# A change to a kernel

A Trainium2 kernel in raw Bass. Each change is traced through the code before it is run; then its result is given, and at the end why.

## The inputs

The reference program's inputs, by name, type and shape:

~~~text
L0_attn_x: float32 [1, 2048, 128]
L0_attn_Wk: float32 [128, 128]
L0_attn_bk: float32 [128]
L0_attn_Wv: float32 [128, 128]
L0_attn_bv: float32 [128]
L0_attn_ln_g: float32 [128]
L0_attn_ln_b: float32 [128]
L0_attn_Wo: float32 [128, 128]
L0_attn_bo: float32 [128]
L0_ffn_Wqkv: float32 [6, 128, 3072]
L0_ffn_q_scale: float32 [6, 64]
L0_ffn_k_scale: float32 [6, 64]
L0_ffn_Wo: float32 [6, 1024, 128]
L0_ffn_ln_g: float32 [6, 128]
L0_ffn_ln_b: float32 [6, 128]
L0_ffn_W1: float32 [6, 128, 682]
L0_ffn_b1: float32 [6, 682]
L0_ffn_W2: float32 [6, 341, 128]
L0_ffn_b2: float32 [6, 128]
L0_c: float32 [1, 128]
L0_wmod: float32 [128, 768]
~~~

## The kernel

This version passes the check below. Parts that the changes do not touch are left out, as marked.

~~~python
import numpy as np
import concourse.bass as bass
from concourse import mybir
from contextlib import ExitStack
F32 = mybir.dt.float32
BF16 = mybir.dt.bfloat16
I32 = mybir.dt.int32
ALU = mybir.AluOpType
ACT = mybir.ActivationFunctionType
AX = mybir.AxisListType.X
N, D = 2048, 128
P = 128
NT = N // P
LAYERS, H, DH, W = 6, 16, 64, 32
HP = H // 2
NW = P // W
INNER = H * DH
DI = 341
CH = 512
NC_ = N // CH
NQ = N * D // (P * 4)
PARTS = [(0, NT - CH // P), (NT - CH // P, NT)]
KT = [128, 128, DI - 256]
LN_EPS = 1e-5
NORM_GUARD = 1e-24
MASKED = -1e30
RSQRT_MAGIC = 0x5F3759DF
C_ID, C_TRI, C_ONE, C_AVG, C_CEN, C_MASK, C_MASK0 = 0, 128, 256, 384, 512, 640, 704
C_KS, C_RSQ, C_EPS, C_END = 768, 769, 785, 786
R_BKV, R_G, R_B, R_BO, R_END = 0, 256, 384, 512, 640
L_G, L_B, L_B2, L_BA, L_BG, L_END = 0, 1, 2, 3, 6, 9
GATE_BANK, A_BANK, Y_BANK = 4, 5, 3
CENTRE_BANK, STD_BANK, STAT_BANK = [1, 4, 5, 1], [4, 6, 7, 2], 1
STAT_ROW, STAT_BIAS = 128, 16
QK_BANK, V_BANK = [0, 1, 6, 7], [2, 3]
AD_SILU, AD_MOD, AD_XC1, AD_H, AD_KV, AD_PRE, AD_XC2, AD_N, AD_XC3, AD_H2, C_OUT = 4, 18, 21, 37, 40, 97, 129, 145, 152, 168, 170
AA_EXPC, AA_SQ1, AA_HT, AA_KSQ, AA_MEM, AA_SQ2, AA_NT, AA_SQ3, A_XT = range(1, 10)
A_MOD, A_T1, A_KV, A_CUM, A_T2, A_WO, A_T3, C_T = range(1, 9)
FREE = 1
NEWTON = 3
NORM_LINKS = 1 + 2 + 3 * NEWTON
PERM = [[0, 1, 2, 3], [1, 0, 3, 2], [2, 3, 0, 1], [3, 2, 1, 0]]
SIGN = [[1, 1, 1, 1], [-1, 1, -1, 1], [-1, 1, 1, -1], [-1, -1, 1, 1]]
def program(nc, x_d, cst_d, row_d, c_d, wmod_d, wkv_d, woa_d, tab_d, scl_d, wqkv_d, wo_d, w1_d, w2_d, prm_d,
            out_d):
    ctx = ExitStack()
    with ctx:
        def sb(name, shape, dt=F32):
            return ctx.enter_context(nc.sbuf_tensor(name, shape, dt))
        def sem(name):
            return ctx.enter_context(nc.semaphore(name))
# ... lines 52 to 69 left out
        tr = sb("tr", [P, 4, 2, 512])
        t1, t2 = (tr[:, 2 * j:2 * j + 2, :, :].rearrange("p a b n -> p (a b n)") for j in range(2))
        u = sb("u", [P, 2 * INNER])
        ss = sb("ss", [P, 2 * H])
# ... lines 74 to 86 left out
        oT = od[:, INNER:2 * INNER].rearrange("p (k n) -> p k n", n=P)
        fg = sb("fg", [P, 3, CH])
        st, st2, st3 = (fg[:, j, :] for j in range(3))
        fxn = sb("fxn", [P, NC_, CH])
        fvar, frs, fra = (sb(n, [P, NT]) for n in ("fvar", "frs", "fra"))
        frow = sb("frow", [P, 2, P])
# ... lines 93 to 96 left out
        ps = ctx.enter_context(nc.psum_tensor("ps", [P, 8, 512], F32))
        v_scr = nc.dram_tensor("v_scratch", [W + N, 2 * HP * DH], F32, kind="Internal").ap()
        in_x, in_cst, in_vec, in_wa = sem("in_x"), sem("in_cst"), sem("in_vec"), sem("in_wa")
        in_tab, in_prm, zero_row = sem("in_tab"), sem("in_prm"), sem("zero_row")
        in_wqkv, in_wo, in_w12 = sem("in_wqkv"), sem("in_wo"), sem("in_w12")
# ... lines 102 to 104 left out
        v_stored, v_frames = sem("v_stored"), sem("v_frames")
        squared, rotated, added, sq_summed, link = sem("squared"), sem("rotated"), sem("added"), sem("sq_summed"), sem("link")
        q_normed, k_normed, q_trans, k_trans = sem("q_normed"), sem("k_normed"), sem("q_trans"), sem("k_trans")
        q_evac, k_evac, k_carried = sem("q_evac"), sem("k_evac"), sem("k_carried")
        scored, max_ready, shifted, exp_done = sem("scored"), sem("max_ready"), sem("shifted"), sem("exp_done")
        sum_ready, rsum_ready = sem("sum_ready"), sem("rsum_ready")
        p_trans, p_evac, av_done, o_normed = sem("p_trans"), sem("p_evac"), sem("av_done"), sem("o_normed")
        o_trans, o_evac, y_done, x_added = sem("o_trans"), sem("o_evac"), sem("y_done"), sem("x_added")
        f_xs, f_cen, f_sq, f_var, f_cp = sem("f_xs"), sem("f_cen"), sem("f_sq"), sem("f_var"), sem("f_cp")
        f_link, f_bsum, f_bias, f_rows, f_rowcopy = sem("f_link"), sem("f_bsum"), sem("f_bias"), sem("f_rows"), sem("f_rowcopy")
        f_std, f_bc, f_xn, f_prm = sem("f_std"), sem("f_bc"), sem("f_xn"), sem("f_prm")
        f_gate, f_a, f_gelu, f_ag, f_y, f_x = sem("f_gate"), sem("f_a"), sem("f_gelu"), sem("f_ag"), sem("f_y"), sem("f_x")
        out_done = sem("out_done")
        ident = cst[:, C_ID:C_ID + P]
        block = ctx.enter_context(nc.Block())
        fxs = sq[:, 0:N].rearrange("p (c n) -> p c n", n=CH)
        fsq = t1[:, 0:N].rearrange("p (c n) -> p c n", n=CH)
        avg = cst[:, C_AVG:C_AVG + 1]
        cen = cst[:, C_CEN:C_CEN + P]
        @block.sync
        def _(sp):
# ... lines 126 to 143 left out
            def load_attention(L):
                rows, n_proj, n_y = (snap(x) for x in (L * P, L * (6 * NT) + FREE, L * NT + FREE))
                sp.wait_ge(proj_done, n_proj)
                sp.dma_start(wbuf[:, :], wqkv_d[bass.ds(rows, P), :]).then_inc(in_wqkv, 16)
                sp.wait_ge(y_done, n_y)
                sp.dma_start(wo[:, :, :], wo_d[bass.ds(rows, P), :].rearrange("p (k d) -> p k d", d=D)).then_inc(in_wo, 16)
            def load_ffn(L):
                rows, n_f = snap(L * P), snap(L * NC_ + FREE)
                sp.wait_ge(f_y, n_f)
                sp.dma_start(w1[:, :], w1_d[bass.ds(rows, P), :]).then_inc(in_w12, 16)
                sp.dma_start(w2[:, :, :], w2_d[bass.ds(rows, P), :].rearrange("p (k d) -> p k d", d=D)).then_inc(in_w12, 16)
            def move_v(t, g):
                even, odd, n_v, n_fr, n_st, n_av = (snap(x) for x in (t * P, t * P + W, g * 2 + 2 + FREE, g * 64 + FREE, g * 16 + 16 + FREE, g + FREE))
                sp.wait_ge(v_frames, n_fr)
                sp.wait_ge(v_evac, n_v)
                sp.dma_start(v_scr[bass.ds(odd, P), :], vs[:, :, :].rearrange("p a n -> p (a n)")).then_inc(v_stored, 16)
                sp.wait_ge(av_done, n_av)
                sp.wait_ge(v_stored, n_st)
                for a in range(2):
                    for w, first in enumerate((even, odd)):
                        src = v_scr[bass.ds(first, P), a * HP * DH:(a + 1) * HP * DH]
                        sp.dma_start(vf[DH * a:DH * a + DH, a, w:NW:2, :],
                                     src.rearrange("(w p) n -> p w n", p=2 * W)).then_inc(v_frames, 16)
            load_attention(0)
            sp.wait_ge(a_pe, A_WO)
            def layer(L):
                move_v(0, L * NT)
                load_ffn(L)
                with sp.Fori(1, NT) as t:
                    move_v(t, L * NT + t)
# ... lines 174 to 183 left out
        def _(pool):
# ... lines 185 to 191 left out
            def finish_qk(g):
# ... lines 193 to 195 left out
                for j in range(2):
                    pool.wait_ge(rotated, g * 4 + 2 * j + 2 + FREE)
                    for x in range(2):
                        lo, hi = slice(32 * x, 32 * x + 32), slice(32 - 32 * x, 64 - 32 * x)
                        pool.tensor_tensor(uh[:, j, :, :, lo], th[:, j, :, 0, :, lo], th[:, j, :, 1, :, hi], ALU.add).then_inc(added, 1)
                pool.wait_ge(link, g * NORM_LINKS + NORM_LINKS)
                for j, done in enumerate((q_normed, k_normed)):
                    pool.wait_ge(added, g * 4 + 2 * j + 2 + FREE)
                    x = u[:, j * INNER:(j + 1) * INNER].rearrange("p (h d) -> p h d", d=DH)
                    pool.tensor_tensor(x, x, rn[:, j * H:(j + 1) * H].unsqueeze(2).broadcast_to([P, H, DH]), ALU.mult).then_inc(done, 1)
            pool.wait_ge(in_tab, 32)
            def first_tiles(L):
                pool.wait_ge(rotated, L * (4 * NT) + FREE)
                pool.tensor_tensor(tabl[:, :, :], tab[:, :, :],
                                   scl[:, bass.ds(L, 1), :].broadcast_to([P, NT, 4 * DH]), ALU.mult).then_inc(tabs_ready, 1)
                finish_qk(L * NT)
                finish_qk(L * NT + 1)
# ... lines 213 to 220 left out
        def _(act):
            step = [0]
            def did(ins, sem_=a_act):
                step[0] += 1
                ins.then_inc(sem_, 1)
                return step[0]
            act.wait_ge(in_vec, 48)
            assert did(act.activation(st[:, 1:2], st[:, 0:1], ACT.Exp, scale=-1.0)) == AA_EXPC
            act.wait_ge(a_dve, AD_XC1)
            assert did(act.activation(tok(t2), tok(t1), ACT.Square)) == AA_SQ1
            act.wait_ge(a_pe, A_T1)
            assert did(act.activation(u[:, 0:N], ps[:, 0:4, :].rearrange("p b n -> p (b n)"), ACT.Copy)) == AA_HT
            act.wait_ge(a_dve, AD_KV)
            assert did(act.activation(sq[:, 0:N], t1[:, 0:N], ACT.Square)) == AA_KSQ
            act.wait_ge(a_pe, A_CUM)
            assert did(act.activation(t2[:, 0:N], ps[:, 0:4, :].rearrange("p b n -> p (b n)"), ACT.Copy)) == AA_MEM
            act.wait_ge(a_dve, AD_XC2)
            assert did(act.activation(tok(t2), tok(u), ACT.Square)) == AA_SQ2
            act.wait_ge(a_pe, A_T2)
            assert did(act.activation(t1[:, 0:N], ps[:, 4:8, :].rearrange("p b n -> p (b n)"), ACT.Copy)) == AA_NT
            act.wait_ge(a_dve, AD_XC3)
            assert did(act.activation(tok(t2), tok(t1), ACT.Square)) == AA_SQ3
            act.wait_ge(a_pe, A_T3)
            act.wait_ge(cleared, 3)
            assert did(act.activation(xT[:, 1:1 + N], ps[:, 4:8, :].rearrange("p b n -> p (b n)"), ACT.Copy)) == A_XT
            def evac_v(g):
                act.wait_ge(v_stored, g * 16 + FREE)
                for a in range(2):
                    act.wait_ge(proj_done, g * 6 + a + 5 + FREE)
                    act.activation(vs[:, a, :], ps[:, V_BANK[a], :], ACT.Copy).then_inc(v_evac, 1)
            def squares(g, chunks):
                act.wait_ge(sq_summed, g + FREE)
                for c in chunks:
                    act.wait_ge(proj_done, g * 6 + c + 1 + FREE)
                    act.activation(sq[:, c * 512:c * 512 + 512], ps[:, QK_BANK[c], :], ACT.Square).then_inc(squared, 1)
            def probabilities(g):
                act.wait_ge(shifted, g + 1 + FREE)
                act.activation(pr[:, :, :], pr[:, :, :], ACT.Exp, scale=8.0).then_inc(exp_done, 1)
            def evac_p(g):
                act.wait_ge(av_done, g + FREE)
                for b in range(2):
                    act.wait_ge(p_trans, g * 2 + b + 1 + FREE)
                    act.activation(pT[:, 4 * b:4 * b + 4, :], bank(2 + b), ACT.Copy).then_inc(p_evac, 1)
            def evac_q(g):
                act.wait_ge(scored, g + FREE)
                act.activation(kT[:, :, :, 0:W], kT[:, :, :, P:P + W], ACT.Copy, scale=cst[:, C_KS:C_KS + 1]).then_inc(k_carried, 1)
                for b in range(2):
                    act.wait_ge(q_trans, g * 2 + b + 1)
                    act.activation(qT[:, 4 * b:4 * b + 4, :], bank(2 + b), ACT.Copy).then_inc(q_evac, 1)
            def evac_k(g, b):
                act.wait_ge(k_carried, g + 1)
                act.wait_ge(k_trans, g * 2 + b + 1 + FREE)
                for a in range(2):
                    r = slice(DH * a, DH * a + DH)
                    act.activation(kT[r, a, 4 * b:4 * b + 4, W:W + P], bank(b)[r], ACT.Copy).then_inc(k_evac, 1)
            def evac_o(g):
                act.wait_ge(y_done, g + FREE)
                for b in range(2):
                    act.wait_ge(o_trans, g * 2 + b + 1 + FREE)
                    act.activation(oT[:, 4 * b:4 * b + 4, :], bank(2 + b), ACT.Copy).then_inc(o_evac, 1)
            def bank(b):
                return ps[:, b, :].rearrange("p (a n) -> p a n", n=P)
            def centred(L, c):
                act.wait_ge(f_cen, L * NC_ + c + 1)
                act.wait_ge(f_prm, L + 1)
                act.activation(fxn[:, c, :], ps[:, CENTRE_BANK[c], :], ACT.Copy, scale=pl[:, L_G:L_G + 1]).then_inc(f_cp, 1)
                act.activation(fsq[:, c, :], ps[:, CENTRE_BANK[c], :], ACT.Square).then_inc(f_sq, 1)
            def gates(L, c):
                act.wait_ge(f_bias, L * 2 + 2)
                act.wait_ge(f_ag, L * (3 * NC_) + 3 * c + FREE)
                act.wait_ge(f_y, L * NC_ + c + FREE)
                for k in range(3):
                    act.wait_ge(f_gate, L * (3 * NC_) + 3 * c + k + 1)
                    act.activation(fg[0:KT[k], k, :], ps[0:KT[k], GATE_BANK, :], ACT.Gelu,
                                   bias=b1[0:KT[k], 1, k:k + 1]).then_inc(f_gelu, 1)
            def layer(L, more):
                with act.Fori(0, NT - 2) as t:
                    g = L * NT + t
                    squares(g + 2, (0, 1))
                    probabilities(g)
                    squares(g + 2, (2, 3))
                    evac_v(g + 2)
                    evac_p(g)
                    evac_q(g + 1)
                    evac_k(g + 1, 0)
                    evac_o(g)
                    evac_k(g + 1, 1)
                g = L * NT + NT - 1
                probabilities(g - 1)
                evac_p(g - 1)
                evac_q(g)
                evac_k(g, 0)
                evac_o(g - 1)
                evac_k(g, 1)
                centred(L, 0)
                probabilities(g)
                centred(L, 1)
                evac_p(g)
                centred(L, 2)
                evac_o(g)
                centred(L, 3)
                n = (L + 1) * NT
                gates(L, 0)
                gates(L, 1)
                if more:
                    squares(n, range(4))
                    evac_v(n)
                gates(L, 2)
                if more:
                    squares(n + 1, range(4))
                    evac_v(n + 1)
                gates(L, 3)
                if more:
                    evac_q(n)
                    evac_k(n, 0)
                    evac_k(n, 1)
            for t in range(2):
                squares(t, range(4))
                evac_v(t)
            evac_q(0)
            evac_k(0, 0)
            evac_k(0, 1)
            with act.Fori(0, LAYERS - 1) as L:
                layer(L, True)
            layer(LAYERS - 1, False)
        @block.tensor
        def _(pe):
            step = [0]
            def did(ins):
                step[0] += 1
                ins.then_inc(a_pe, 1)
                return step[0]
            def tile(b, t):
                return ps[:, b + t // 4, (t % 4) * P:(t % 4) * P + P]
            pe.wait_ge(a_dve, AD_SILU)
            for j in range(2):
                mm = pe.matmul(ps[:, 6 + j, 0:384], st2[:, 0:P], wo[:, 3 * j:3 * j + 3, :], start=True, stop=True)
            assert did(mm) == A_MOD
            pe.wait_ge(a_dve, AD_H)
            for t in range(NT):
                mm = pe.transpose(tile(0, t), tok(sq)[:, t, :], ident)
            assert did(mm) == A_T1
            pe.wait_ge(a_act, AA_HT)
            pe.wait_ge(a_dve, AD_MOD)
            pe.wait_ge(in_wa, 32)
            for t in range(NT):
                mm = pe.matmul(ps[:, t // 2, (t % 2) * 256:(t % 2) * 256 + 256], u[:, t * P:t * P + P], w1[:, 0:256], start=True, stop=True)
            assert did(mm) == A_KV
            pe.wait_ge(a_dve, AD_PRE)
            for t in range(NT):
                mm = pe.matmul(tile(0, t), cst[:, C_TRI:C_TRI + P], tok(u)[:, t, :], start=True, stop=(t == 0))
                if t:
                    mm = pe.matmul(tile(0, t), cst[:, C_ONE:C_ONE + P], pre[:, t, :], start=False, stop=True)
            assert did(mm) == A_CUM
            pe.wait_ge(a_dve, AD_N)
            for t in range(NT):
                mm = pe.transpose(tile(4, t), tok(u)[:, t, :], ident)
            assert did(mm) == A_T2
            pe.wait_ge(a_act, AA_NT)
            for t in range(NT):
                mm = pe.matmul(tile(0, t), t1[:, t * P:t * P + P], w1[:, 256:384], start=True, stop=True)
            assert did(mm) == A_WO
            pe.wait_ge(a_dve, AD_H2)
            for t in range(NT):
                mm = pe.transpose(tile(4, t), tok(t1)[:, t, :], ident)
            assert did(mm) == A_T3
            def project(g, before, chunks, ffn_x):
                if 0 in chunks:
                    pe.wait_ge(xs_ready, g * 2 + 2)
                    pe.wait_ge(x_added, before + FREE)
                    pe.wait_ge(rotated, g * 4 + FREE)
                for c in chunks:
                    if c == 2:
                        pe.wait_ge(o_normed, before + FREE)
                    if c == 4:
                        pe.wait_ge(v_evac, g * 2 + FREE)
                    if c == 5:
                        pe.wait_ge(f_x, ffn_x + FREE)
                    pe.matmul(ps[:, (QK_BANK + V_BANK)[c], :], xs[:, :], wbuf[:, c * 512:c * 512 + 512],
                              start=True, stop=True).then_inc(proj_done, 1)
            def transpose4(bk, src, b, done):
                for j in range(4):
                    mm = pe.transpose(ps[:, bk, j * P:j * P + P], src[:, (4 * b + j) * P:(4 * b + j + 1) * P], ident)
                mm.then_inc(done, 1)
            def transpose_qk(g, projected):
                pe.wait_ge(q_normed, g + 1)
                pe.wait_ge(v_evac, projected * 2 + FREE)
                for b in range(2):
                    transpose4(2 + b, u[:, 0:INNER], b, q_trans)
                pe.wait_ge(k_normed, g + 1 + FREE)
                pe.wait_ge(rotated, projected * 4 - 2 + FREE)
                for b in range(2):
                    transpose4(b, u[:, INNER:2 * INNER], b, k_trans)
            def scores(g, m):
                pe.wait_ge(k_evac, g * 4 + 4)
                pe.wait_ge(q_evac, g * 2 + 2)
                pe.wait_ge(shifted, g + FREE)
                for b in range(2):
                    bk = ps[:, 4 + b, :]
                    pe.matmul(bk, identb[:, :], maskb[:, m, :, :].rearrange("p h n -> p (h n)"), start=True, stop=True)
                    for j in range(4):
                        hp = 4 * b + j
                        for w in range(NW):
                            last = pe.matmul(ps[W * w:W * w + W, 4 + b, j * P:j * P + P], qT[:, hp, W * w:W * w + W],
                                             kT[:, :, hp, W * w:W * w + 2 * W], start=False, stop=True,
                                             skip_group_check=True)
                last.then_inc(scored, 1)
            def transpose_p(g, projected):
                pe.wait_ge(exp_done, g + 1)
                pf = pr[:, :, :].rearrange("p h n -> p (h n)")
                for b in range(2):
                    pe.wait_ge(v_evac, projected * 2 - 1 + b + FREE)
                    transpose4(2 + b, pf, b, p_trans)
            def values(g, projected):
                pe.wait_ge(v_frames, g * 64 + 64 + FREE)
                pe.wait_ge(o_normed, g + FREE)
                for b in range(2):
                    pe.wait_ge(rotated, projected * 4 - 1 + b + FREE)
                    pe.wait_ge(p_evac, g * 2 + 1 + b)
                    for j in range(4):
                        hp = 4 * b + j
                        for w in range(NW):
                            last = pe.matmul(ps[W * w:W * w + W, 6 + b, j * P:j * P + P],
                                             pT[:, hp, W * w:W * w + W], vf[:, :, w, hp * DH:hp * DH + DH],
                                             start=True, stop=True)
                last.then_inc(av_done, 1)
            def transpose_o(g, transposed):
                pe.wait_ge(o_normed, g + 1 + FREE)
                for b in range(2):
                    pe.wait_ge(q_evac, transposed * 2 - 1 + b)
                    transpose4(2 + b, o, b, o_trans)
            def project_o(g, transposed):
                pe.wait_ge(k_evac, transposed * 4 - 2)
                pe.wait_ge(x_added, g + FREE)
                for k in range(HP):
                    pe.wait_ge(o_evac, g * 2 + 1 + k // 4)
                    mm = pe.matmul(ps[:, 0, 0:P], wo[:, k, :], oT[:, k, :], start=(k == 0), stop=(k == HP - 1))
                mm.then_inc(y_done, 1)
            def centre(L, c):
                f = L * NC_ + c
                pe.wait_ge(f_xs, f * 2 + 2)
                pe.matmul(ps[:, CENTRE_BANK[c], :], cen, fxs[:, c, :], start=True, stop=True).then_inc(f_cen, 1)
            def variance(L, c):
                f = L * NC_ + c
                pe.wait_ge(f_cp, f + 1)
                pe.wait_ge(f_sq, f + 1)
                for j in range(CH // P):
                    t = 4 * c + j
                    mm = pe.matmul(ps[:, STAT_BANK, t:t + 1], fsq[:, c, j * P:j * P + P], avg, start=True, stop=True)
                mm.then_inc(f_var, 1)
            def bias(L):
                pe.wait_ge(in_w12, L * 32 + 32)
                pe.wait_ge(f_prm, L + 1)
                for h in range(2):
                    for k in range(3):
                        i, c0 = STAT_BIAS + 3 * h + k, DI * h + P * k
                        mm = pe.matmul(ps[0:KT[k], STAT_BANK, i:i + 1], w1[:, c0:c0 + KT[k]], pl[:, L_B:L_B + 1], start=True, stop=True)
                mm.then_inc(f_bsum, 1)
            def std_rows(L, part):
                lo, hi = PARTS[part]
                pe.wait_ge(f_std, L * 2 + part + 1)
                pe.wait_ge(f_bias, L * 2 + 2)
                pe.transpose(ps[0:hi - lo, STAT_BANK, STAT_ROW:STAT_ROW + P], frs[:, lo:hi], ident).then_inc(f_rows, 1)
            def std_everywhere(L, c):
                part = int(c == NC_ - 1)
                lo, hi = PARTS[part]
                pe.wait_ge(f_rowcopy, L * 2 + part + 1)
                for j in range(CH // P):
                    t = 4 * c + j - lo
                    mm = pe.matmul(ps[:, STD_BANK[c], j * P:j * P + P], ident[0:hi - lo, t:t + 1].broadcast_to([hi - lo, P]),
                                   frow[0:hi - lo, part, :], start=True, stop=True)
                mm.then_inc(f_bc, 1)
            def gate_and_a(L, c, ks=range(3)):
                f = L * NC_ + c
                pe.wait_ge(f_xn, f + 1)
                for k in ks:
                    i = L * (3 * NC_) + 3 * c + k
                    pe.wait_ge(f_gelu, i)
                    pe.matmul(ps[0:KT[k], GATE_BANK, :], w1[:, DI + P * k:DI + P * k + KT[k]], fxn[:, c, :],
                              start=True, stop=True).then_inc(f_gate, 1)
                    pe.wait_ge(f_ag, i + FREE)
                    pe.matmul(ps[0:KT[k], A_BANK, :], w1[:, P * k:P * k + KT[k]], fxn[:, c, :],
                              start=True, stop=True).then_inc(f_a, 1)
            def ffn_out(L, c):
                pe.wait_ge(f_x, L * NC_ + c + FREE)
                for k in range(3):
                    pe.wait_ge(f_ag, L * (3 * NC_) + 3 * c + k + 1 + FREE)
                    mm = pe.matmul(ps[:, Y_BANK, :], w2[0:KT[k], k, :], fg[0:KT[k], k, :], start=(k == 0), stop=(k == 2))
                mm.then_inc(f_y, 1)
            def layer(L, more):
                with pe.Fori(0, NT - 2) as t:
                    g = L * NT + t
                    project(g + 2, g, range(6), L * NC_)
                    transpose_p(g, g + 3)
                    values(g, g + 3)
                    transpose_qk(g + 1, g + 3)
                    transpose_o(g, g + 2)
                    project_o(g, g + 2)
                    scores(g + 1, 0)
                end = L * NT + NT
                g = L * NT + NT - 1
                transpose_p(g - 1, end)
                values(g - 1, end)
                transpose_qk(g, end)
                transpose_o(g - 1, end)
                project_o(g - 1, end)
                scores(g, 0)
                centre(L, 0)
                pe.wait_ge(shifted, g + 1 + FREE)
                centre(L, 1)
                centre(L, 2)
                transpose_p(g, end)
                for c in range(NC_ - 1):
                    variance(L, c)
                bias(L)
                values(g, end)
                transpose_o(g, end)
                std_rows(L, 0)
                project_o(g, end)
                std_everywhere(L, 0)
                centre(L, NC_ - 1)
                n = (L + 1) * NT
                gate_and_a(L, 0, (0,))
                std_everywhere(L, 1)
                gate_and_a(L, 0, (1,))
                std_everywhere(L, 2)
                gate_and_a(L, 0, (2,))
                variance(L, NC_ - 1)
                ffn_out(L, 0)
                std_rows(L, 1)
                gate_and_a(L, 1, (0,))
                std_everywhere(L, NC_ - 1)
                gate_and_a(L, 1, (1, 2))
                if more:
                    pe.wait_ge(in_wqkv, L * 16 + 32)
                    project(n, n, range(4), 0)
                ffn_out(L, 1)
                if more:
                    project(n, n, (4, 5), L * NC_ + 2)
                gate_and_a(L, 2)
                if more:
                    project(n + 1, n, range(4), 0)
                    pe.wait_ge(v_evac, n * 2 + 2 + FREE)
                ffn_out(L, 2)
                if more:
                    project(n + 1, n, (4, 5), L * NC_ + 3)
                gate_and_a(L, 3)
                if more:
                    transpose_qk(n, n + 2)
                    pe.wait_ge(q_evac, n * 2 + 2)
                ffn_out(L, 3)
                if more:
                    pe.wait_ge(in_wo, L * 16 + 32)
                    scores(n, 1)
            pe.wait_ge(masks_ready, 3)
            pe.wait_ge(in_wqkv, 16)
            pe.wait_ge(in_wo, 16)
# ... lines 578 to 581 left out
            with pe.Fori(0, LAYERS - 1) as L:
                layer(L, True)
            layer(LAYERS - 1, False)
            pe.wait_ge(f_x, LAYERS * NC_ + FREE)
            for t in range(NT):
                mm = pe.transpose(tile(0, t), xT[:, 1 + t * P:1 + t * P + P], ident)
            assert did(mm) == C_T
        @block.vector
        def _(v):
            step = [0]
            def did(ins):
                step[0] += 1
                ins.then_inc(a_dve, 1)
                v.wait_ge(a_dve, step[0])
                return step[0]
            def rsqrt(y, s, a):
                yield lambda: v.tensor_scalar(a.bitcast(I32), s.bitcast(I32), 1, None, ALU.arith_shift_right)
                yield lambda: v.tensor_scalar(y.bitcast(I32), a.bitcast(I32), -1.0, float(RSQRT_MAGIC), ALU.mult, ALU.add)
                for _ in range(NEWTON):
                    yield lambda: v.scalar_tensor_tensor(a, y, -0.5, y, ALU.mult, ALU.mult)
                    yield lambda: v.tensor_tensor(a, a, s, ALU.mult)
                    yield lambda: v.scalar_tensor_tensor(y, a, 1.5, y, ALU.add, ALU.mult)
            def centre(dst, src):
                do = did
                do(v.tensor_reduce(st[:, 0:NT], src, AX, ALU.add))
                do(v.tensor_scalar(st[:, 0:NT], st[:, 0:NT], -1.0 / D, None, ALU.mult))
                return do(v.tensor_tensor(dst, src, st[:, 0:NT].unsqueeze(2).broadcast_to([P, NT, D]), ALU.add))
            def normalise(dst, src, square, squared_step):
                v.wait_ge(a_act, squared_step)
                did(v.tensor_reduce(st[:, 0:NT], square, AX, ALU.add))
                did(v.tensor_scalar(st[:, 0:NT], st[:, 0:NT], 1.0 / D, LN_EPS, ALU.mult, ALU.add))
                for newton in rsqrt(st2[:, 0:NT], st[:, 0:NT], st3[:, 0:NT]):
                    did(newton())
                return did(v.tensor_tensor(dst, src, st2[:, 0:NT].unsqueeze(2).broadcast_to([P, NT, D]), ALU.mult))
            def over_tiles(r):
                return r.unsqueeze(1).broadcast_to([P, NT, D])
            def quat_mul(dst, a, b, tmp, conj):
                sg = lambda i, c: SIGN[i][c] * (-1 if conj and PERM[i][c] else 1)
                for c in range(4):
                    did(v.scalar_tensor_tensor(dst[:, :, c], a[:, :, 0], float(sg(0, c)), b[:, :, c], ALU.mult, ALU.mult))
                for i in range(1, 4):
                    for c in range(4):
                        did(v.tensor_tensor(tmp, a[:, :, i], b[:, :, PERM[i][c]], ALU.mult))
                        n = did(v.tensor_tensor(dst[:, :, c], dst[:, :, c], tmp, ALU.add if sg(i, c) > 0 else ALU.subtract))
                return n
# ... lines 627 to 646 left out
            v.wait_ge(in_x, 16)
            n = centre(tok(t1), x1[:, :, :])
            assert n == AD_XC1, n
            normalise(tok(t1), tok(t1), tok(t2), AA_SQ1)
# ... lines 651 to 656 left out
            did(v.tensor_tensor(tok(t2), kv[:, :, D:2 * D], over_tiles(row[:, R_BKV + D:R_BKV + 2 * D]), ALU.add))
            n = did(v.tensor_tensor(tok(t1), kv[:, :, 0:D], over_tiles(row[:, R_BKV:R_BKV + D]), ALU.add))
            assert n == AD_KV, n
            v.wait_ge(a_act, AA_KSQ)
            did(v.tensor_reduce(st[:, :], quats(sq), AX, ALU.add))
            did(v.tensor_scalar(st[:, :], st[:, :], NORM_GUARD, None, ALU.max))
            for newton in rsqrt(st2[:, :], st[:, :], st3[:, :]):
                did(newton())
            did(v.tensor_tensor(quats(t1), quats(t1), st2[:, :].unsqueeze(2).broadcast_to([P, NQ, 4]), ALU.mult))
            quat_mul(quats(u), quats(t2), quats(t1), st[:, :], False)
            n = did(v.tensor_copy(pre[:, 1, :], tok(u)[:, 0, :]))
            for t in range(2, NT):
                n = did(v.tensor_tensor(pre[:, t, :], pre[:, t - 1, :], tok(u)[:, t - 1, :], ALU.add))
            assert n == AD_PRE, n
            v.wait_ge(a_act, AA_MEM)
            quat_mul(quats(sq), quats(t2), quats(t1), st[:, :], True)
            did(v.tensor_tensor(tok(sq), tok(sq), cst[:, C_RSQ:C_RSQ + NT].unsqueeze(2).broadcast_to([P, NT, D]), ALU.mult))
            n = centre(tok(u), tok(sq))
            assert n == AD_XC2, n
            normalise(tok(u), tok(u), tok(t2), AA_SQ2)
# ... lines 677 to 680 left out
            y = ps[:, 0:4, :].rearrange("p b (t d) -> p (b t) d", d=D)
            did(v.tensor_tensor(tok(t1), y, over_tiles(row[:, R_BO:R_BO + D]), ALU.add))
            did(v.tensor_tensor(t1[:, 0:N], t1[:, 0:N], h_keep, ALU.add))
            did(v.tensor_tensor(tok(t1), tok(t1), over_tiles(ga), ALU.mult))
            did(v.tensor_tensor(x1[:, :, :], x1[:, :, :], tok(t1), ALU.add))
            n = centre(tok(t1), x1[:, :, :])
            assert n == AD_XC3, n
            normalise(tok(t1), tok(t1), tok(t2), AA_SQ3)
            did(v.tensor_tensor(tok(t1), tok(t1), over_tiles(cb), ALU.mult))
            n = did(v.tensor_tensor(tok(t1), tok(t1), over_tiles(sb_), ALU.add))
            assert n == AD_H2, n
            def stage(t, g):
                v.wait_ge(proj_done, g * 6 + FREE)
                v.tensor_scalar(xs[0:64, :], xT[0:64, bass.ds(t * P + 1, P)], 1.0, None, ALU.mult).then_inc(xs_ready, 1)
                v.tensor_scalar(xs[64:P, :], xT[64:P, bass.ds(t * P, P)], 1.0, None, ALU.mult).then_inc(xs_ready, 1)
            def rotate(t, g):
                v.wait_ge(added, g * 4 + FREE)
                for c in range(4):
                    v.wait_ge(squared, g * 4 + c + 1)
                    q = ps[:, QK_BANK[c], :].rearrange("p (h d) -> p h d", d=DH).unsqueeze(1).broadcast_to([P, 2, 8, DH])
                    j = 2 * (c // 2)
                    cs = tabl[:, bass.ds(t, 1), j * DH:(j + 2) * DH].rearrange("p a (s d) -> p s a d", d=DH).broadcast_to([P, 2, 8, DH])
                    v.tensor_tensor(tr[:, c, :, :].rearrange("p s (h d) -> p s h d", d=DH), q, cs, ALU.mult).then_inc(rotated, 1)
            def sum_squares(g):
                v.wait_ge(squared, g * 4 + 4)
                v.tensor_reduce(ss[:, :], sq[:, :].rearrange("p (h d) -> p h d", d=DH), AX, ALU.add).then_inc(sq_summed, 1)
            def inv_norms(g):
                v.wait_ge(sq_summed, g + 1 + FREE)
                v.wait_ge(k_normed, g + FREE)
                v.tensor_scalar(ss[:, :], ss[:, :], NORM_GUARD, None, ALU.max).then_inc(link, 1)
                for n, newton in enumerate(rsqrt(rn[:, :], ss[:, :], ra[:, :])):
                    v.wait_ge(link, g * NORM_LINKS + n + 1)
                    newton().then_inc(link, 1)
            def shift_by_max(g):
                v.wait_ge(scored, g + 1 + FREE)
                v.wait_ge(p_trans, g * 2 + FREE)
                s = ps[:, 4:6, :].rearrange("p b (h n) -> p (b h) n", n=2 * W)
                v.tensor_reduce(mx[:, :], s, AX, ALU.max).then_inc(max_ready, 1)
                v.wait_ge(max_ready, g + 1)
                v.tensor_tensor(pr[:, :, :], s, mx[:, :].unsqueeze(2).broadcast_to([P, H, 2 * W]), ALU.subtract).then_inc(shifted, 1)
            def inv_sums(g):
                v.wait_ge(exp_done, g + 1)
                v.tensor_reduce(rs[:, :], pr[:, :, :], AX, ALU.add).then_inc(sum_ready, 1)
                v.wait_ge(sum_ready, g + 1)
                v.reciprocal(ri[:, :], rs[:, :]).then_inc(rsum_ready, 1)
            def output(g):
                v.wait_ge(rsum_ready, g + 1)
                v.wait_ge(av_done, g + 1 + FREE)
                v.wait_ge(o_trans, g * 2 + FREE)
                a = ps[:, 6:8, :].rearrange("p b (h n) -> p (b h) n", n=DH)
                v.tensor_tensor(o.rearrange("p (h n) -> p h n", n=DH), a,
                                ri[:, :].unsqueeze(2).broadcast_to([P, H, DH]), ALU.mult).then_inc(o_normed, 1)
            def add_x(t, g):
                v.wait_ge(y_done, g + 1 + FREE)
                xt = xT[:, bass.ds(t * P + 1, P)]
                v.tensor_tensor(xt, ps[:, 0, 0:P], xt, ALU.add).then_inc(x_added, 1)
            v.wait_ge(in_prm, 16)
            v.wait_ge(a_act, A_XT)
            def shift(L, c):
                v.wait_ge(sq_summed, L * NT + NT + FREE)
                v.wait_ge(x_added, L * NT + (c + 1) * (CH // P) + FREE)
                v.tensor_copy(fxs[0:64, c, :], xT[0:64, 1 + c * CH:1 + c * CH + CH]).then_inc(f_xs, 1)
                v.tensor_copy(fxs[64:P, c, :], xT[64:P, c * CH:c * CH + CH]).then_inc(f_xs, 1)
            def inv_deviations(L, part):
                lo, hi = PARTS[part]
                n = (L * 2 + part) * (NORM_LINKS - 1)
                v.wait_ge(f_var, L * NC_ + (hi * P) // CH)
                if part == 0:
                    v.wait_ge(f_bsum, L + 1)
                v.tensor_scalar(fvar[:, lo:hi], ps[:, STAT_BANK, lo:hi], 1.0, LN_EPS, ALU.mult, ALU.add).then_inc(f_link, 1)
                steps = list(rsqrt(frs[:, lo:hi], fvar[:, lo:hi], fra[:, lo:hi]))
                for i, newton in enumerate(steps):
                    v.wait_ge(f_link, n + i + 1)
                    ins = newton().then_inc(f_link if i + 1 < len(steps) else f_std, 1)
            def copy_rows(L, part):
                lo, hi = PARTS[part]
                v.wait_ge(f_rows, L * 2 + part + 1)
                v.tensor_copy(frow[0:hi - lo, part, :], ps[0:hi - lo, STAT_BANK, STAT_ROW:STAT_ROW + P]).then_inc(f_rowcopy, 1)
            def biases(L):
                v.wait_ge(f_bsum, L + 1)
                own, more = pl[:, L_BA:L_BA + 6].rearrange("p (h k) -> p h k", k=3), ps[:, STAT_BANK, STAT_BIAS:STAT_BIAS + 6].rearrange("p (h k) -> p h k", k=3)
                v.tensor_tensor(b1[:, :, 0:2], own[:, :, 0:2], more[:, :, 0:2], ALU.add).then_inc(f_bias, 1)
                v.tensor_tensor(b1[0:KT[2], :, 2:3], own[0:KT[2], :, 2:3], more[0:KT[2], :, 2:3], ALU.add).then_inc(f_bias, 1)
            def normalise_chunk(L, c):
                f = L * NC_ + c
                v.wait_ge(f_bc, f + 1)
                v.wait_ge(f_cp, f + 1)
                v.tensor_tensor(fxn[:, c, :], ps[:, STD_BANK[c], :], fxn[:, c, :], ALU.mult).then_inc(f_xn, 1)
            def gated(L, c, ks=range(3)):
                v.wait_ge(f_bias, L * 2 + 2)
                for k in ks:
                    i = L * (3 * NC_) + 3 * c + k + 1
                    v.wait_ge(f_a, i)
                    v.wait_ge(f_gelu, i)
                    g_ = fg[0:KT[k], k, :]
                    v.scalar_tensor_tensor(g_, ps[0:KT[k], A_BANK, :], b1[0:KT[k], 0, k:k + 1], g_, ALU.add, ALU.mult).then_inc(f_ag, 1)
            def ffn_add_x(L, c):
                v.wait_ge(f_y, L * NC_ + c + 1 + FREE)
                xt = xT[:, 1 + c * CH:1 + c * CH + CH]
                v.scalar_tensor_tensor(xt, ps[:, Y_BANK, :], pl[:, L_B2:L_B2 + 1], xt, ALU.add, ALU.add).then_inc(f_x, 1)
            def layer(L, more):
                v.wait_ge(f_x, L * NC_ + FREE)
                v.tensor_copy(pl[:, :], prm[:, bass.ds(L, 1), :].rearrange("p a n -> p (a n)")).then_inc(f_prm, 1)
                with v.Fori(0, NT - 2) as t:
                    g = L * NT + t
                    stage(t + 2, g + 2)
                    shift_by_max(g)
                    rotate(t + 2, g + 2)
                    inv_sums(g)
                    output(g)
                    sum_squares(g + 2)
                    inv_norms(g + 2)
                    add_x(t, g)
                g = L * NT + NT - 1
                shift_by_max(g - 1)
                for c in range(NC_ - 1):
                    shift(L, c)
                inv_sums(g - 1)
                output(g - 1)
                add_x(NT - 2, g - 1)
                shift_by_max(g)
                inv_sums(g)
                inv_deviations(L, 0)
                v.wait_ge(f_prm, L + 1)
                biases(L)
                output(g)
                copy_rows(L, 0)
                add_x(NT - 1, g)
                shift(L, NC_ - 1)
                n = (L + 1) * NT
                normalise_chunk(L, 0)
                gated(L, 0, (0,))
                normalise_chunk(L, 1)
                gated(L, 0, (1,))
                normalise_chunk(L, 2)
                gated(L, 0, (2,))
                inv_deviations(L, 1)
                ffn_add_x(L, 0)
                copy_rows(L, 1)
                if more:
                    v.wait_ge(f_x, L * NC_ + 1 + FREE)
                    stage(0, n)
                    v.wait_ge(tabs_ready, L + 2)
                gated(L, 1, (0,))
                normalise_chunk(L, 3)
                gated(L, 1, (1, 2))
                if more:
                    rotate(0, n)
                ffn_add_x(L, 1)
                if more:
                    sum_squares(n)
                    inv_norms(n)
                    stage(1, n + 1)
                gated(L, 2)
                if more:
                    rotate(1, n + 1)
                ffn_add_x(L, 2)
                gated(L, 3)
                if more:
                    sum_squares(n + 1)
                    inv_norms(n + 1)
                ffn_add_x(L, 3)
            for t in range(2):
                stage(t, t)
                if not t:
                    v.wait_ge(tabs_ready, 1)
                rotate(t, t)
                sum_squares(t)
                inv_norms(t)
            with v.Fori(0, LAYERS - 1) as L:
                layer(L, True)
            layer(LAYERS - 1, False)
            v.wait_ge(a_pe, C_T)
            y = ps[:, 0:4, :].rearrange("p b (t d) -> p (b t) d", d=D)
            did(v.tensor_tensor(tok(t1), y, over_tiles(gb), ALU.mult))
            n = did(v.tensor_tensor(x1[:, :, :], x1[:, :, :], tok(t1), ALU.add))
            assert n == C_OUT, n
def rotary_tables():
    f = np.float32
# ... lines 860 to 869 left out
    carry = np.tile(base ** (P / (W // 2)), P // len(base))
# ... lines 871 to 887 left out
def kernel(**inputs):
# ... lines 889 to 894 left out
    v = wqkv[:, :, 2 * INNER:].reshape(LAYERS, D, HP, 2, DH).transpose(0, 1, 3, 2, 4).reshape(LAYERS, D, INNER)
    qs, ks = a["L0_ffn_q_scale"], a["L0_ffn_k_scale"]
    w2 = np.zeros((LAYERS, 3 * P, D), f)
    w2[:, :DI] = a["L0_ffn_W2"]
# ... lines 899 to 903 left out
    arrays = {
# ... lines 905 to 911 left out
        "tab": tab,
        "scl": np.concatenate([qs, qs, ks, ks], 1),
        "wqkv": np.concatenate([wqkv[:, :, :2 * INNER], v], 2).reshape(LAYERS * D, 3 * INNER),
        "wo": a["L0_ffn_Wo"].reshape(LAYERS, HP, P, D).transpose(0, 2, 1, 3).reshape(LAYERS * P, HP * D),
# ... lines 916 to 921 left out
    args = [nc.dram_tensor(k, x.shape, mybir.dt.from_np(x.dtype), kind="ExternalInput").ap() for k, x in arrays.items()]
    out = nc.dram_tensor("out", [N, D], F32, kind="ExternalOutput").ap()
# ... lines 924 to 927 left out
~~~

## The check

Each version is built for the chip and then run in the instruction-level simulator with its race detector on. The run must end, and the outputs must be finite and agree with the reference within bounds. A version can fail by a data race, a semaphore race, a deadlock, NaN or inf, wrong values, a read of memory that it has not written, or a refusal by the build. The simulator fills memory that was never written with NaN and refuses most reads of bytes that still belong to an earlier tile.

## Change 1, to the kernel above

~~~diff
--- before.py
+++ after.py
@@ -30,7 +30,7 @@
 R_BKV, R_G, R_B, R_BO, R_END = 0, 256, 384, 512, 640
 L_G, L_B, L_B2, L_BA, L_BG, L_END = 0, 1, 2, 3, 6, 9
 GATE_BANK, A_BANK, Y_BANK = 4, 5, 3
-CENTRE_BANK, STD_BANK, STAT_BANK = [1, 4, 5, 1], [4, 6, 7, 2], 1
+CENTRE_BANK, STD_BANK, STAT_BANK = [0, 1, 6, 1], [1, 0, 1, 2], 1
 STAT_ROW, STAT_BIAS = 128, 16
 QK_BANK, V_BANK = [0, 1, 6, 7], [2, 3]
 AD_SILU, AD_MOD, AD_XC1, AD_H, AD_KV, AD_PRE, AD_XC2, AD_N, AD_XC3, AD_H2, C_OUT = 4, 18, 21, 37, 40, 97, 129, 145, 152, 168, 170
@@ -285,11 +285,12 @@
                 act.wait_ge(f_prm, L + 1)
                 act.activation(fxn[:, c, :], ps[:, CENTRE_BANK[c], :], ACT.Copy, scale=pl[:, L_G:L_G + 1]).then_inc(f_cp, 1)
                 act.activation(fsq[:, c, :], ps[:, CENTRE_BANK[c], :], ACT.Square).then_inc(f_sq, 1)
-            def gates(L, c):
-                act.wait_ge(f_bias, L * 2 + 2)
-                act.wait_ge(f_ag, L * (3 * NC_) + 3 * c + FREE)
-                act.wait_ge(f_y, L * NC_ + c + FREE)
-                for k in range(3):
+            def gates(L, c, ks=range(3)):
+                if 0 in ks:
+                    act.wait_ge(f_bias, L * 2 + 2)
+                    act.wait_ge(f_ag, L * (3 * NC_) + 3 * c + FREE)
+                    act.wait_ge(f_y, L * NC_ + c + FREE)
+                for k in ks:
                     act.wait_ge(f_gate, L * (3 * NC_) + 3 * c + k + 1)
                     act.activation(fg[0:KT[k], k, :], ps[0:KT[k], GATE_BANK, :], ACT.Gelu,
                                    bias=b1[0:KT[k], 1, k:k + 1]).then_inc(f_gelu, 1)
@@ -306,21 +307,23 @@
                     evac_o(g)
                     evac_k(g + 1, 1)
                 g = L * NT + NT - 1
+                centred(L, 0)
+                centred(L, 1)
                 probabilities(g - 1)
+                centred(L, 2)
                 evac_p(g - 1)
                 evac_q(g)
                 evac_k(g, 0)
                 evac_o(g - 1)
                 evac_k(g, 1)
-                centred(L, 0)
                 probabilities(g)
-                centred(L, 1)
                 evac_p(g)
-                centred(L, 2)
+                gates(L, 0, (0,))
+                gates(L, 0, (1,))
                 evac_o(g)
+                gates(L, 0, (2,))
                 centred(L, 3)
                 n = (L + 1) * NT
-                gates(L, 0)
                 gates(L, 1)
                 if more:
                     squares(n, range(4))
@@ -460,13 +463,13 @@
                 f = L * NC_ + c
                 pe.wait_ge(f_xs, f * 2 + 2)
                 pe.matmul(ps[:, CENTRE_BANK[c], :], cen, fxs[:, c, :], start=True, stop=True).then_inc(f_cen, 1)
-            def variance(L, c):
-                f = L * NC_ + c
-                pe.wait_ge(f_cp, f + 1)
-                pe.wait_ge(f_sq, f + 1)
-                for j in range(CH // P):
-                    t = 4 * c + j
-                    mm = pe.matmul(ps[:, STAT_BANK, t:t + 1], fsq[:, c, j * P:j * P + P], avg, start=True, stop=True)
+            def variances(L, part):
+                lo, hi = PARTS[part]
+                last = L * NC_ + hi * P // CH
+                pe.wait_ge(f_cp, last)
+                pe.wait_ge(f_sq, last)
+                for t in range(lo, hi):
+                    mm = pe.matmul(ps[:, STAT_BANK, t:t + 1], t1[:, t * P:t * P + P], avg, start=True, stop=True)
                 mm.then_inc(f_var, 1)
             def bias(L):
                 pe.wait_ge(in_w12, L * 32 + 32)
@@ -485,6 +488,8 @@
                 part = int(c == NC_ - 1)
                 lo, hi = PARTS[part]
                 pe.wait_ge(f_rowcopy, L * 2 + part + 1)
+                if c == 2:
+                    pe.wait_ge(f_xn, L * NC_ + 1)
                 for j in range(CH // P):
                     t = 4 * c + j - lo
                     mm = pe.matmul(ps[:, STD_BANK[c], j * P:j * P + P], ident[0:hi - lo, t:t + 1].broadcast_to([hi - lo, P]),
@@ -492,7 +497,8 @@
                 mm.then_inc(f_bc, 1)
             def gate_and_a(L, c, ks=range(3)):
                 f = L * NC_ + c
-                pe.wait_ge(f_xn, f + 1)
+                if 0 in ks:
+                    pe.wait_ge(f_xn, f + 1)
                 for k in ks:
                     i = L * (3 * NC_) + 3 * c + k
                     pe.wait_ge(f_gelu, i)
@@ -519,43 +525,49 @@
                     scores(g + 1, 0)
                 end = L * NT + NT
                 g = L * NT + NT - 1
+                centre(L, 0)
+                centre(L, 1)
+                centre(L, 2)
                 transpose_p(g - 1, end)
+                variances(L, 0)
+                bias(L)
                 values(g - 1, end)
+                pe.wait_ge(f_bias, L * 2 + 2)
                 transpose_qk(g, end)
                 transpose_o(g - 1, end)
                 project_o(g - 1, end)
+                pe.wait_ge(k_evac, g * 4 + 4)
+                std_rows(L, 0)
                 scores(g, 0)
-                centre(L, 0)
+                std_everywhere(L, 0)
+                pe.wait_ge(x_added, g + FREE)
+                std_everywhere(L, 1)
                 pe.wait_ge(shifted, g + 1 + FREE)
-                centre(L, 1)
-                centre(L, 2)
+                gate_and_a(L, 0, (0,))
                 transpose_p(g, end)
-                for c in range(NC_ - 1):
-                    variance(L, c)
-                bias(L)
+                std_everywhere(L, 2)
                 values(g, end)
+                gate_and_a(L, 0, (1,))
                 transpose_o(g, end)
-                std_rows(L, 0)
+                gate_and_a(L, 0, (2,))
+                pe.wait_ge(f_xn, L * NC_ + 2)
                 project_o(g, end)
-                std_everywhere(L, 0)
+                pe.wait_ge(f_xn, L * NC_ + 3)
                 centre(L, NC_ - 1)
                 n = (L + 1) * NT
-                gate_and_a(L, 0, (0,))
-                std_everywhere(L, 1)
-                gate_and_a(L, 0, (1,))
-                std_everywhere(L, 2)
-                gate_and_a(L, 0, (2,))
-                variance(L, NC_ - 1)
                 ffn_out(L, 0)
+                gate_and_a(L, 1, (0,))
+                variances(L, 1)
+                gate_and_a(L, 1, (1, 2))
                 std_rows(L, 1)
-                gate_and_a(L, 1, (0,))
+                if more:
+                    pe.wait_ge(in_wqkv, L * 16 + 32)
+                    pe.wait_ge(f_rowcopy, L * 2 + 2)
+                    project(n, n, range(4), 0)
                 std_everywhere(L, NC_ - 1)
-                gate_and_a(L, 1, (1, 2))
-                if more:
-                    pe.wait_ge(in_wqkv, L * 16 + 32)
-                    project(n, n, range(4), 0)
                 ffn_out(L, 1)
                 if more:
+                    pe.wait_ge(f_xn, L * NC_ + NC_)
                     project(n, n, (4, 5), L * NC_ + 2)
                 gate_and_a(L, 2)
                 if more:
@@ -744,7 +756,7 @@
             def inv_deviations(L, part):
                 lo, hi = PARTS[part]
                 n = (L * 2 + part) * (NORM_LINKS - 1)
-                v.wait_ge(f_var, L * NC_ + (hi * P) // CH)
+                v.wait_ge(f_var, L * 2 + part + 1)
                 if part == 0:
                     v.wait_ge(f_bsum, L + 1)
                 v.tensor_scalar(fvar[:, lo:hi], ps[:, STAT_BANK, lo:hi], 1.0, LN_EPS, ALU.mult, ALU.add).then_inc(f_link, 1)
@@ -792,52 +804,56 @@
                     inv_norms(g + 2)
                     add_x(t, g)
                 g = L * NT + NT - 1
-                shift_by_max(g - 1)
                 for c in range(NC_ - 1):
                     shift(L, c)
+                shift_by_max(g - 1)
                 inv_sums(g - 1)
-                output(g - 1)
-                add_x(NT - 2, g - 1)
-                shift_by_max(g)
-                inv_sums(g)
                 inv_deviations(L, 0)
                 v.wait_ge(f_prm, L + 1)
                 biases(L)
+                output(g - 1)
+                add_x(NT - 2, g - 1)
+                copy_rows(L, 0)
+                shift_by_max(g)
+                normalise_chunk(L, 0)
+                normalise_chunk(L, 1)
+                inv_sums(g)
+                gated(L, 0, (0,))
+                normalise_chunk(L, 2)
                 output(g)
-                copy_rows(L, 0)
+                gated(L, 0, (1,))
+                gated(L, 0, (2,))
                 add_x(NT - 1, g)
                 shift(L, NC_ - 1)
                 n = (L + 1) * NT
-                normalise_chunk(L, 0)
-                gated(L, 0, (0,))
-                normalise_chunk(L, 1)
-                gated(L, 0, (1,))
-                normalise_chunk(L, 2)
-                gated(L, 0, (2,))
-                inv_deviations(L, 1)
                 ffn_add_x(L, 0)
-                copy_rows(L, 1)
                 if more:
                     v.wait_ge(f_x, L * NC_ + 1 + FREE)
                     stage(0, n)
                     v.wait_ge(tabs_ready, L + 2)
                 gated(L, 1, (0,))
+                inv_deviations(L, 1)
+                gated(L, 1, (1, 2))
+                copy_rows(L, 1)
+                if more:
+                    rotate(0, n)
                 normalise_chunk(L, 3)
-                gated(L, 1, (1, 2))
-                if more:
-                    rotate(0, n)
                 ffn_add_x(L, 1)
                 if more:
+                    stage(1, n + 1)
                     sum_squares(n)
+                gated(L, 2, (0,))
+                if more:
                     inv_norms(n)
-                    stage(1, n + 1)
-                gated(L, 2)
+                gated(L, 2, (1, 2))
                 if more:
                     rotate(1, n + 1)
                 ffn_add_x(L, 2)
-                gated(L, 3)
+                gated(L, 3, (0,))
                 if more:
                     sum_squares(n + 1)
+                gated(L, 3, (1, 2))
+                if more:
                     inv_norms(n + 1)
                 ffn_add_x(L, 3)
             for t in range(2):
~~~

### Trace

1. Hunks, in order.
- Constants: CENTRE_BANK becomes [0,1,6,1] and STD_BANK [1,0,1,2]; STAT_BANK stays 1.
- ACT `gates` takes `ks`, with its three entry waits only for k=0.
- ACT layer end: `centred(L,0..2)` move ahead of `evac_q(g)`; gates of chunk 0 are split around `evac_o(g)`. These touch fxn, fsq, fg, f_cp, f_sq.
- PE: `variance` becomes `variances(L, part)`, one f_var per part, reading `t1`.
- PE: `std_everywhere` gains an f_xn wait for c=2; `gate_and_a` waits f_xn only for k=0.
- PE layer end is reordered: centres first, statistics before `transpose_qk(g)`, extra waits on f_bias, k_evac, x_added, f_xn and f_rowcopy.
- DVE: the f_var wait becomes L*2+part+1.
- DVE layer end is reordered to match, with `gated` split by k.

2. f_var counts. `variances` increments once per part. In layer 0, part 0 gives 1 and part 1 gives 2; the wait is 0*2+part+1 = 1, 2. In layer 5 they are 11 and 12. PARTS = [(0,12),(12,16)], so `last` is 12*128//512 = 3, then 4, which matches f_cp and f_sq. The columns t = 0..11 and 12..15 of t1 equal the old fsq slices. The counts agree.

3. Bank 1 now holds the statistics, then k transposes, then statistics rows. Does `transpose_qk(15)` overwrite columns 0..21 before DVE reads them? `pe.wait_ge(f_bias, L * 2 + 2)` stands before it. DVE reads the variance columns in `inv_deviations`, waits on that instruction's f_link, and then runs `biases`. The overwrite is ordered. `std_rows(L,0)` writes bank 1 after `pe.wait_ge(k_evac, g * 4 + 4)`, which covers both k evacuations. Closed.

4. Bank 1 as STD[0], STD[2] and CENTRE[3]. STD[0] follows f_rowcopy, so the rows are copied. STD[2] waits f_xn ≥ L*4+1, after `normalise_chunk(L,0)` read bank 1. Centre 3 waits f_xn ≥ L*4+3. Bank 0: STD[1] waits x_added for tile 14, and `project_o(15)` waits f_xn ≥ L*4+2. Bank 6: `values(14)` follows the f_cp and f_sq waits in `variances`. Each reader has a wait.

5. `centre(L,0)` in bank 0 after `project_o(13)`: has `add_x(13)` read it? The PE waits f_xs ≥ f*2+2. Those increments come from copies queued on DVE after `add_x(13)`, whose queue the Trainium skill's PSUM page calls strict FIFO. That page does not spell out completion order for DVE, so this access leans on queue order alone, whereas `project_o` waits x_added explicitly. It stays a weaker point. `centre(L,1)` in bank 1: the last reader is `evac_k(14,1)`, and `scores(14)` waited k_evac for it. `centre(L,2)` in bank 6: `transpose_o(13)` waited o_normed of tile 13.

6. Deadlock walk, layer 0. DVE does shift 0..2, giving f_xs 6, then shift_by_max(14). PE runs centres 0..2. ACT runs centred 0 and 1, probabilities(14), centred 2, evac_p(14). PE then passes transpose_p(14), variances, bias and values(14). DVE runs inv_sums(14), inv_deviations(0) and biases; f_bias reaches 2. PE transposes q and k of tile 15, then o of 14 after output(14). copy_rows(0) allows std 0; normalise 0 follows shift_by_max(15), whose `scores(15)` was already issued. gate k=0, transpose_p(15) and evac_p(15) precede gates k=0. transpose_o(15) needs output(15), which needs gated k=0 and norm 2, both available. The second part needs f_cp 4 from centred(3), after gates k=2, whose f_gate is issued before `project_o(15)`. No cycle appears.

7. The moved `centred` also writes fsq: `act.activation(fsq[:, c, :], ... ACT.Square)`. Who else uses those bytes? `fsq = t1[:, 0:N]`, and t1 is `tr[:, 0:2, :, :]`. So fsq chunk 0 is tr[:,0,0,:], chunk 1 is tr[:,0,1,:], and chunk 2 is tr[:,1,0,:]. `rotate` writes `tr[:, c, :, :]` and increments rotated; Pool's `finish_qk` waits rotated, reads `th[:, j, :, 0, :, lo]` and `th[:, j, :, 1, :, hi]`, and increments added. The definition of th is left out, but the rotated/added handshake, with `v.wait_ge(added, g * 4 + FREE)` guarding the tr write, leaves tr as what th views.

8. At layer end tr holds tile 15's rotary products, written by `rotate(15)` in loop trip t=13. Is Pool's read of them finished before ACT squares into fsq chunk 0? Going backwards from ACT:
- `act.wait_ge(f_cen, L*NC_+c+1)` leads to PE `centre(L,0)`.
- `centre` waits only f_xs. PE's last Pool-related waits before it are q_normed ≥ 15 and k_normed ≥ 15+FREE, in `transpose_qk(14)`. Those cover tile 14.
- f_xs leads to DVE `shift`, waiting sq_summed ≥ 16+FREE and x_added ≥ 4+FREE. Neither comes from Pool.
- DVE earlier: `rotate(15)` waited added ≥ 60+FREE, tile 14's adds; `inv_norms(15)` waited k_normed ≥ 15+FREE, again tile 14.
- ACT's own f_prm wait is DVE's, from the start of the layer.
No wait on this path needs added ≥ 62+FREE or q_normed ≥ 16.

9. Could the unseen first lines of `finish_qk` (193 to 195) supply the order? A wait among them can only delay Pool's work on tile 15; on this path it cannot hold ACT back. Any delay of Pool makes the overlap wider.

10. Before the change, `centre(L,0)` followed `transpose_qk(g)` on PE, whose `pe.wait_ge(q_normed, g + 1)` is 16 for tile 15. Pool increments q_normed only after its adds for tile 15, so the fsq write was ordered behind the th reads. ACT's `evac_q(g)` before `centred(L,0)` gave the same. The move drops both. The new first wait on q_normed 16 stands after `variances`, which itself waits for all three Squares.

11. Timing: Pool may begin tile 15's adds once rotated arrives and its own waits clear. PE meanwhile does transpose_o(13), project_o(13) and scores(14). The read may finish early by luck, but this access pair, with no semaphore path, is a race for the detector. If it did overlap, q of tile 15 would take centred squares. The other direction, DVE writing tr by `rotate(0,n)` against `variances(L,1)` reading t1, is ordered through f_var and inv_deviations(1).

12. Weighing: counts, PSUM bank reuse and progress hold up on the printed lines. The fault met first is the unordered pair in layer 0: Pool's `tensor_tensor` reading th for tile 15, j=0, against ACT's Square into fsq chunk 0 (chunks 1 and 2 likewise). Wrong values would only follow from the same overlap. The forecast is a data race in SBUF.

Verdict before the run: it fails with a data race (chance of passing: 8 in 100).

### Result

The version failed with a data race.

~~~text
RaceCondition: Single-core race (core 0)
WRITE(tr) without proper synchronization with prior op READ(tr) which is Pool instruction #103, but this WRITE is only synchronized with Pool instructions through #102.
Prior Instruction I-345 :  PL TensorTensor wait:S[rotated]>=R[Pool_tmp_342] out=[dt.float32@u_set:[[2048, 128], [64, 16], [1, 32]]] in=[dt.float32@tr_set:[[4096, 128], [1024, 2], [64, 8], [1, 32]], dt.float32@tr_set+544:[[4096, 128], [1024, 2], [64, 8], [1, 32]]] op=AluOpType.add  update:S[added]++1
Current Instruction I-637 : ACT Activation out=[dt.float32@tr_set:[[4096, 128], [1, 512]]] in=[dt.float32@ps_set:[[4096, 128], [1, 512]], 0, 1, 0] func=ActivationFunctionType.Square  update:S[f_sq]++1
~~~

## Trying a fix

Step 8 found this fault. Pool #103 is the first j=0 add of tile 15, reading `tr` at 0 and +544; I-637 is ACT's Square into `fsq` chunk 0, synchronized only through #102. ACT needs tile 15's adds, 64 + FREE in layer 0, before its first Square.

~~~diff
--- before.py
+++ after.py
@@ -285,4 +285,6 @@
                 act.wait_ge(f_prm, L + 1)
                 act.activation(fxn[:, c, :], ps[:, CENTRE_BANK[c], :], ACT.Copy, scale=pl[:, L_G:L_G + 1]).then_inc(f_cp, 1)
+                if c == 0:
+                    act.wait_ge(added, L * (4 * NT) + 4 * NT + FREE)
                 act.activation(fsq[:, c, :], ps[:, CENTRE_BANK[c], :], ACT.Square).then_inc(f_sq, 1)
             def gates(L, c, ks=range(3)):
~~~

All four tile-15 adds now precede the Squares of chunks 0 to 2, and the moved centres stay early. The next `added` increments need `rotate(0, n)`, which follows ACT's later squares, so the count is settled. Tile 15's adds need `rotated` and likely the k transposes of tile 14, both already issued, so no cycle is expected. A second fault in the reordered bank reuse could still show; the printed waits make that unlikely. Chance of passing: 84 in 100.

The patched version passed the check.

The pass confirms that waiting for Pool's adds before the first Square closes the race; the patched version was not run on a chip. It cures the fault, with slightly more order than needed. "ACT needs tile 15's adds, 64 + FREE" overstates it: `t1` covers j=0, so 62 + FREE is enough. What is given up is overlap of the Squares with the j=1 adds. Pool's wait on tile 14's k transposes was a guess at left-out lines.

## Why change 1 failed

The deciding rule, that engines run independently and are ordered only by semaphores, comes from the Trainium skill's architecture page. Before the change, `pe.wait_ge(q_normed, g + 1)` in `transpose_qk(g)` and, on ACT, `evac_q(g)` stood between Pool's adds for the last tile and the Square. Change 1 moved the Squares of chunks 0 to 2 ahead of both, so a chip could overwrite rotary products before Pool reads them (not run).

The trace in hindsight. Steps 7, 8 and 10 decided it: the alias of `fsq` with `tr`, the missing path, and the dropped `q_normed` wait. The pair forecast in step 12, j=0 against chunk 0, is the pair in the message.

Step 7 inferred the view `th` from the handshake, because its definition is left out; the message's `tr_set` operands agree with it. Step 9 rested on left-out lines of `finish_qk`, soundly, since no wait ahead of the Square needed Pool's work on tile 15.

Step 5's doubt about bank 0, resting on DVE queue order, drew no complaint in the patched version. That settles it for the simulator, not for the chip. The PSUM reuse and progress arguments of steps 3, 4 and 6 fit that pass too.

To carry over. When a write moves earlier past waits that were its only link to another engine's reads of the same bytes, follow the remaining waits back to that engine and check that they cover the last of those reads. Here they covered tile 14, not tile 15.
